# A change to a kernel

A Trainium2 kernel in Tile for eight cores. Each change is traced through the code before it is run; then its result is given, and at the end why.

## The inputs

From the reference program:

~~~python
kernel_name = 'mk_seq_postln_d1_jaxref_r4_6c9aba'
~~~

The reference program's inputs, by name, type and shape, before any split over the cores:

~~~text
L0_attn_x: bfloat16 [1, 4096, 256]
L0_attn_Wq: bfloat16 [256, 256]
L0_attn_bq: bfloat16 [256]
L0_attn_Wk: bfloat16 [256, 64]
L0_attn_bk: bfloat16 [64]
L0_attn_Wv: bfloat16 [256, 64]
L0_attn_bv: bfloat16 [64]
L0_attn_Wo: bfloat16 [256, 256]
L0_attn_bo: bfloat16 [256]
L0_ffn_W_r: bfloat16 [256, 256]
L0_ffn_W_k: bfloat16 [256, 256]
L0_ffn_W_v: bfloat16 [256, 256]
L0_ffn_mu_r: bfloat16 [256]
L0_ffn_mu_k: bfloat16 [256]
~~~

## The kernel

This version passes the check below.

~~~python
from concourse import bass, mybir
from concourse.libnrt import PhysicalAddress, get_dma_mask_from_physical, logical_to_physical_core_id
from concourse.masks import make_identity
BF = mybir.dt.bfloat16
F32 = mybir.dt.float32
ACT = mybir.ActivationFunctionType
ALU = mybir.AluOpType
ENG = mybir.EngineType
NEG = -1.0e30
def input_shard_spec():
    return {}
def kernel(tc, ins, outs):
    nc = tc.nc
    x = ins["L0_attn_x"]
    out = outs[0]
    groups = [list(range(8))]
    with (
        tc.sbuf_pool(name="const", bufs=1) as cp,
        tc.sbuf_pool(name="work", bufs=2) as wp,
        tc.psum_pool(name="ps_s", bufs=2) as ps_s,
        tc.psum_pool(name="ps_a", bufs=2) as ps_a,
        tc.psum_pool(name="ps_t", bufs=1) as ps_t,
        tc.psum_pool(name="ps_o", bufs=1) as ps_o,
    ):
        junk = cp.tile([128, 512], BF, name="junk")
        nc.vector.memset(junk[:], 0.0)
        brow = cp.tile([128, 704], BF, name="brow")
        nc.vector.memset(brow[:], 0.0)
        pid = nc.sync.partition_id()
        x_sb = cp.tile([128, 5, 256], BF, name="x_sb")
        wq = cp.tile([128, 2, 256], BF, name="wq")
        wk = cp.tile([128, 2, 64], BF, name="wk")
        wv = cp.tile([128, 2, 64], BF, name="wv")
        wo = cp.tile([128, 2, 256], BF, name="wo")
        wr = cp.tile([128, 2, 256], BF, name="wr")
        wkf = cp.tile([128, 2, 256], BF, name="wkf")
        wvf = cp.tile([128, 2, 256], BF, name="wvf")
        vm = cp.tile([16, 128], BF, name="vm")
        dummy = cp.tile([128, 1], F32, name="dummy")
        def kxn(ap):
            return ap.rearrange("(o p) n -> p o n", p=128)
        def xrows(start, n):
            return x[0, bass.ds(start, n), :].rearrange("(t p) c -> p t c", p=128)
        nc.vector.memset(vm[:], 0.0)
        nc.scalar.dma_start(wk[:], kxn(ins["L0_attn_Wk"][:, :]))
        nc.scalar.dma_start(wq[:], kxn(ins["L0_attn_Wq"][:, :]))
        nc.scalar.activation(dummy[:], junk[:, 0:1], ACT.Exp)
        braw = cp.tile([1, 320], BF, name="braw")
        nc.gpsimd.dma_start(braw[:, 0:256], ins["L0_attn_bq"][:].unsqueeze(0))
        nc.gpsimd.dma_start(braw[:, 256:320], ins["L0_attn_bk"][:].unsqueeze(0))
        nc.sync.dma_start(x_sb[:, 1:3, :], xrows(pid * 512, 256))
        nc.sync.dma_start(x_sb[:, 0:1, :], xrows((pid * 512 + 3968) % 4096, 128))
        nc.sync.dma_start(x_sb[:, 3:5, :], xrows(pid * 512 + 256, 256))
        nc.sync.dma_start(wv[:], kxn(ins["L0_attn_Wv"][:, :]))
        nc.sync.dma_start(brow[0:1, 384:448], ins["L0_attn_bv"][:].unsqueeze(0))
        nc.sync.dma_start(wr[:], kxn(ins["L0_ffn_W_r"][:, :]))
        nc.sync.dma_start(vm[0:2, :], ins["L0_ffn_mu_r"][:].rearrange("(o p) -> o p", p=128))
        nc.sync.dma_start(vm[2:4, :], ins["L0_ffn_mu_k"][:].rearrange("(o p) -> o p", p=128))
        nc.sync.dma_start(wo[:], kxn(ins["L0_attn_Wo"][:, :]))
        nc.sync.dma_start(brow[0:1, 448:704], ins["L0_attn_bo"][:].unsqueeze(0))
        nc.sync.dma_start(wkf[:], kxn(ins["L0_ffn_W_k"][:, :]))
        nc.sync.dma_start(wvf[:], kxn(ins["L0_ffn_W_v"][:, :]))
        ident = cp.tile([128, 128], BF, name="ident")
        make_identity(nc, ident[:])
        row0 = cp.tile([128, 512], BF, name="row0")
        nc.gpsimd.memset(row0[:], 0.0)
        nc.gpsimd.memset(row0[0:1, :], 1.0)
        gm = cp.tile([128, 4], F32, name="gm")
        nc.gpsimd.memset(gm[:], 1.0)
        for hf in range(2):
            sl = gm[64 * hf : 64 * hf + 64, :]
            nc.gpsimd.affine_select(out=sl, in_=sl, compare_op=ALU.is_ge, fill=0.0,
                                    base=0, pattern=[[-16, 4]], channel_multiplier=1)
            nc.gpsimd.affine_select(out=sl, in_=sl, compare_op=ALU.is_ge, fill=0.0,
                                    base=15, pattern=[[16, 4]], channel_multiplier=-1)
        mm = cp.tile([128, 64], BF, name="mm")
        mx = cp.tile([128, 64], BF, name="mx")
        lm = cp.tile([128, 2, 128], BF, name="lm")
        lx = cp.tile([128, 2, 128], BF, name="lx")
        nc.gpsimd.memset(mm[:], 0.0)
        nc.gpsimd.memset(mx[:], 0.0)
        nc.gpsimd.memset(lm[:], 0.0)
        for hf in range(2):
            rows = slice(64 * hf, 64 * hf + 64)
            nc.gpsimd.affine_select(out=mm[rows, :], in_=mm[rows, :], compare_op=ALU.is_ge, fill=NEG,
                                    base=0, pattern=[[1, 64]], channel_multiplier=-1)
            nc.gpsimd.affine_select(out=mx[rows, :], in_=mx[rows, :], compare_op=ALU.is_gt, fill=NEG,
                                    base=0, pattern=[[-1, 64]], channel_multiplier=1)
            nc.gpsimd.memset(mm[64 * hf : 64 * hf + 1, :], NEG)
            for k in range(2):
                idr = ident[rows, 64 * hf : 64 * hf + 64]
                nc.vector.tensor_copy(lm[rows, k, 64:128], idr)
                nc.vector.tensor_copy(lx[rows, k, 0:64], idr)
                nc.vector.tensor_copy(lx[rows, k, 64:128], idr)
                nc.vector.memset(lm[64 * hf : 64 * hf + 1, k, 64:128], 0.0)
        tbl = cp.tile([128, 2, 8], F32, name="tbl")
        nc.gpsimd.memset(tbl[:], 0.0)
        nc.gpsimd.memset(tbl[:, 0, 0:1], 1.0)
        nc.gpsimd.memset(tbl[:, 1, 1:8], 1.0)
        ppid = nc.gpsimd.partition_id()
        core = cp.tile([128, 2], F32, name="core")
        nc.gpsimd.tensor_copy(core[:], tbl[:, :, bass.ds(ppid, 1)].rearrange("p a b -> p (a b)"))
        for hf in range(2):
            row = slice(64 * hf, 64 * hf + 1)
            nc.gpsimd.tensor_scalar(lm[row, 1, 0:64], lm[row, 1, 0:64], core[row, 0:1], None, op0=ALU.add)
            nc.gpsimd.tensor_scalar(lx[row, 1, :], lx[row, 1, :], core[row, 0:1], None, op0=ALU.max)
        nhalf = cp.tile([128, 1], F32, name="nhalf")
        nc.gpsimd.memset(nhalf[:], -0.5)
        nc.vector.tensor_copy(brow[0:1, 256:384].rearrange("a (g e d) -> a g e d", g=4, e=2),
                              braw[:, 256:320].rearrange("a (g d) -> a g d", g=4).unsqueeze(2).to_broadcast([1, 4, 2, 16]))
        nc.vector.tensor_copy(brow[0:1, 0:256].rearrange("a (j g r) -> a g j r", j=2, g=4),
                              braw[:, 0:256].rearrange("a (g j r) -> a g j r", g=4, j=2))
        wk2 = cp.tile([128, 2, 4, 2, 16], BF, name="wk2")
        for e in range(2):
            nc.vector.tensor_copy(wk2[:, :, :, e, :], wk[:].rearrange("p o (g d) -> p o g d", g=4))
        wq2 = cp.tile([128, 2, 2, 4, 32], BF, name="wq2")
        for o in range(2):
            nc.vector.tensor_copy(wq2[:, o].rearrange("p j g r -> p g j r"),
                                  wq[:, o, :].rearrange("p (g j r) -> p g j r", g=4, j=2))
        xT = cp.tile([128, 2, 640], BF, name="xT")
        kr = cp.tile([128, 640], BF, name="kr")
        k4 = cp.tile([128, 4, 640], BF, name="k4")
        qT = cp.tile([128, 2, 514], BF, name="qT")
        vv = cp.tile([128, 9, 4, 17], BF, name="vv")
        nc.gpsimd.memset(vv[:, :, :, 16:17], 1.0)
        starts = [0, 128, 256, 384, 512, 64, 192, 320, 448]
        muc = cp.tile([128, 8], F32, name="muc")
        o_sb = cp.tile([128, 5, 256], BF, name="o_sb")
        rl = cp.tile([128, 5, 16], F32, name="rl")
        zT = cp.tile([128, 2, 514], BF, name="zT")
        z_sb = cp.tile([128, 5, 256], BF, name="z_sb")
        mine = cp.tile([128, 4, 256], BF, name="mine")
        every = cp.tile([128, 7, 4, 256], BF, name="every")
        outv = out[0].rearrange("(r t p) f -> t p r f", r=8, t=4)
        def warm(n):
            s = ps_s.tile([128, 1024], F32, name="s", tag="s")
            for i in range(n):
                nc.tensor.matmul(s[:, 0:512], lhsT=junk[:, 0:128], rhs=junk[:], start=True, stop=True)
        def columns(dst, src, n):
            pc = ps_a.tile([128, 16], BF, name="pc", tag="a")
            nc.tensor.transpose(pc[:], src[:], ident[0:16, 0:16])
            nc.vector.tensor_copy(dst, pc[:, 0:n])
        def xt(t, eng):
            pt = ps_t.tile([128, 2, 128], BF, name="pt", tag="t")
            for o in range(2):
                nc.tensor.transpose(pt[:, o, :], x_sb[:, t, 128 * o : 128 * o + 128], ident[:])
            dst = xT[:, :, 128 * t : 128 * t + 128]
            if eng == "v":
                nc.vector.tensor_copy(dst, pt[:])
            else:
                nc.scalar.copy(dst, pt[:])
        def kproj(t0, t1):
            c0, c1 = 128 * t0, 128 * t1
            pk = ps_a.tile([128, 512], F32, name="pk", tag="a")
            for o in range(2):
                nc.tensor.matmul(pk[:, 0 : c1 - c0], lhsT=wk2[:, o].rearrange("p g e d -> p (g e d)"),
                                 rhs=xT[:, o, c0:c1], start=(o == 0), stop=False)
            nc.tensor.matmul(pk[:, 0 : c1 - c0], lhsT=brow[:, 256:384], rhs=row0[:, 0 : c1 - c0], start=False, stop=True)
            nc.scalar.copy(kr[:, c0:c1], pk[:, 0 : c1 - c0])
            for i in range(4):
                nc.vector.tensor_scalar(k4[:, i, c0:c1], kr[:, c0:c1], gm[:, i : i + 1], None, op0=ALU.mult)
        def qproj(t0, t1, jj):
            c1 = 128 * t1
            q0 = max(128 * t0, 127)
            n = c1 - q0
            pq = ps_a.tile([128, 512], F32, name="pq", tag="a")
            for o in range(2):
                nc.tensor.matmul(pq[:, 0:n], lhsT=wq2[:, o, jj].rearrange("p g r -> p (g r)"),
                                 rhs=xT[:, o, q0:c1], start=(o == 0), stop=False)
            nc.tensor.matmul(pq[:, 0:n], lhsT=brow[:, 128 * jj : 128 * jj + 128], rhs=row0[:, 0:n], start=False, stop=True)
            skip = 128 - q0 if q0 < 128 else 0
            nc.vector.tensor_copy(qT[:, jj, q0 + skip - 128 : c1 - 128], pq[:, skip:n])
            if skip:
                nc.vector.tensor_copy(qT[:, jj, 512:513], pq[:, 0:1])
        def vproj(w0, w1):
            pv = ps_a.tile([128, 5, 64], F32, name="pv", tag="a")
            for w in range(w0, w1):
                for o in range(2):
                    nc.tensor.matmul(pv[:, w - w0, :], lhsT=xT[:, o, starts[w] : starts[w] + 128], rhs=wv[:, o, :],
                                     start=(w == w0 and o == 0), stop=False, skip_group_check=True)
            n = w1 - w0
            nc.tensor.matmul(pv[:, 0:n, :], lhsT=row0[:, 0:128], rhs=brow[:, 384:448].unsqueeze(1).to_broadcast([128, n, 64]),
                             start=False, stop=True, skip_group_check=True)
            nc.vector.tensor_copy(vv[:, w0:w1, :, 0:16], pv[:, 0:n, :].rearrange("p w (g d) -> p w g d", g=4))
        def head(v, jj):
            return 4 * (v // 2) + 2 * jj + v % 2
        probs = {}
        def scores(p, kind, fill=0):
            s = ps_s.tile([128, 1024], F32, name="s", tag="s")
            if kind == 2:
                l, m = lx[:, 1 if p == 0 else 0, :], mx
            else:
                l, m = lm[:, 1 if p + kind == 0 else 0, :], mm
            for _ in range(fill + 1):
                for hf in range(2):
                    rows = slice(64 * hf, 64 * hf + 64)
                    nc.tensor.matmul(s[:, 512 * hf : 512 * hf + 512], lhsT=l[rows],
                                     rhs=m[rows, :].unsqueeze(1).to_broadcast([64, 8, 64]),
                                     start=True, stop=False, skip_group_check=True)
            for i in range(4):
                for hf in range(2):
                    rows = slice(64 * hf, 64 * hf + 64)
                    c = 512 * hf + 128 * i
                    for par in range(2) if kind == 2 else (kind,):
                        b = 2 * p + par
                        if kind == 2:
                            dst, k0, n = s[64 * par : 64 * par + 64, c : c + 128], 64 * b, 64
                        else:
                            dst, k0, n = s[:, c : c + 128], 64 + 64 * b, 128
                        nc.tensor.matmul(dst, lhsT=k4[rows, i, k0 : k0 + n], rhs=qT[rows, :, 64 * b : 64 * b + 64],
                                         start=False, stop=(i == 3), skip_group_check=True)
            pr = wp.tile([128, 1024], BF, name=f"p{kind}", tag=f"p{kind}")
            nc.scalar.activation(pr[:], s[:], ACT.Exp, scale=0.25)
            probs[p, kind] = pr
        def values_main(p):
            po = ps_o.tile([128, 16, 17], F32, name="po", tag="o")
            probs[p, "o"] = po
            for v in range(8):
                for jj in range(2):
                    c = 128 * v + 64 * jj
                    for par in range(2):
                        win = (5 + p) if par == 0 else p + 1
                        nc.tensor.matmul(po[64 * par : 64 * par + 64, head(v, jj), :], lhsT=probs[p, par][:, c : c + 64],
                                         rhs=vv[:, win, v // 2, :], start=(v == 0 and jj == 0), stop=False,
                                         skip_group_check=True)
        def values_extra(p):
            po = probs[p, "o"]
            for v in range(8):
                for jj in range(2):
                    c = 128 * v + 64 * jj
                    for par in range(2):
                        q = slice(64 * par, 64 * par + 64)
                        nc.tensor.matmul(po[q, head(v, jj), :], lhsT=probs[p, 2][q, c : c + 64], rhs=vv[q, p, v // 2, :],
                                         start=False, stop=(v == 7 and jj == 1), skip_group_check=True)
            normalize(p + 1, po, 128)
        def normalize(t, po, n):
            nc.vector.reciprocal(rl[0:n, t, :], po[0:n, :, 16])
            nc.vector.tensor_tensor(
                o_sb[0:n, t, :].rearrange("p (h d) -> p h d", h=16), po[0:n, :, 0:16],
                rl[0:n, t, :].unsqueeze(2).to_broadcast([n, 16, 16]), op=ALU.mult)
        def scores_halo():
            s = ps_s.tile([128, 2, 512], F32, name="s", tag="s")
            for i in range(4):
                for hf in range(2):
                    rows = slice(64 * hf, 64 * hf + 64)
                    nc.tensor.matmul(s[:, hf, 2 * i : 2 * i + 2], lhsT=k4[rows, i, 0:128], rhs=qT[rows, :, 512:513],
                                     start=(i == 0), stop=(i == 3), skip_group_check=True)
            ph = wp.tile([128, 2, 8], BF, name="ph", tag="ph")
            nc.scalar.activation(ph[:], s[:, :, 0:8], ACT.Exp, scale=0.25)
            probs["halo"] = ph
        def values_halo():
            ph = probs["halo"]
            po = ps_o.tile([128, 16, 17], F32, name="po", tag="o")
            for v in range(8):
                for jj in range(2):
                    c = 2 * (v % 4) + jj
                    nc.tensor.matmul(po[0:1, head(v, jj), :], lhsT=ph[:, v // 4, c : c + 1],
                                     rhs=vv[:, 0, v // 2, :], start=(v == 0 and jj == 0), stop=(v == 7 and jj == 1),
                                     skip_group_check=True)
            normalize(0, po, 1)
        def layernorm(dst, src, n):
            st = wp.tile([128, 6], F32, name="st", tag="st")
            mv = wp.tile([128, 2], F32, name="mv", tag="mv")
            ve = wp.tile([128, 2], F32, name="ve", tag="ve")
            nc.vector.bn_stats(st[0:n, :], src)
            nc.vector.bn_aggr(mv[0:n, :], st[0:n, :])
            nc.vector.tensor_scalar(ve[0:n, 0:1], mv[0:n, 1:2], 1e-5, None, op0=ALU.add)
            nc.gpsimd.tensor_tensor(ve[0:n, 1:2], ve[0:n, 0:1], nhalf[0:n, :], op=ALU.pow)
            return lambda: nc.vector.tensor_scalar(dst, src, mv[0:n, 0:1], ve[0:n, 1:2], op0=ALU.subtract, op1=ALU.mult)
        pend = {}
        def rows_of(t):
            return 1 if t == 0 else 128
        def o_transpose(t):
            n = rows_of(t)
            pt = ps_t.tile([128, 2, 128], BF, name="pot", tag="t")
            for o in range(2):
                nc.tensor.transpose(pt[:, o, 0:n], o_sb[0:n, t, 128 * o : 128 * o + 128], ident[0:n, 0:n])
            oT = wp.tile([128, 2, 128], BF, name="oT", tag="oT")
            nc.scalar.copy(oT[:, :, 0:n], pt[:, :, 0:n])
            pend["oT", t] = oT
        def project_out(t):
            n, oT = rows_of(t), pend["oT", t]
            y = ps_a.tile([128, 256], F32, name="y", tag="a")
            xs = slice(127, 128) if t == 0 else slice(0, 128)
            nc.tensor.matmul(y[0:n, :], lhsT=ident[:, xs], rhs=x_sb[:, t, :], start=True, stop=False)
            nc.tensor.matmul(y[0:n, :], lhsT=row0[:, 0:n], rhs=brow[:, 448:704], start=False, stop=False)
            for o in range(2):
                nc.tensor.matmul(y[0:n, :], lhsT=oT[:, o, 0:n], rhs=wo[:, o, :], start=False, stop=(o == 1))
            pend["z", t] = layernorm(z_sb[0:n, t, :], y[0:n, :], n)
        def z_apply(t):
            pend["z", t]()
        def z_transpose(t):
            n = rows_of(t)
            pz = ps_t.tile([128, 2, 128], BF, name="pz", tag="t")
            for o in range(2):
                nc.tensor.transpose(pz[:, o, 0:n], z_sb[0:n, t, 128 * o : 128 * o + 128], ident[0:n, 0:n])
            if t == 0:
                nc.vector.tensor_scalar(zT[:, :, 0:1], pz[:, :, 0:1], core[:, 1:2], None, op0=ALU.mult)
            else:
                nc.vector.tensor_copy(zT[:, :, 128 * t - 127 : 128 * t + 1], pz[:])
        wT = {}
        def ffn_weight(name):
            w = {"r": wr, "k": wkf, "v": wvf}[name]
            pw = ps_a.tile([128, 2, 256], BF, name="pw", tag="a")
            for co in range(2):
                for do in range(2):
                    nc.tensor.transpose(pw[:, co, 128 * do : 128 * do + 128],
                                        w[:, do, 128 * co : 128 * co + 128], ident[:])
            wt = cp.tile([128, 2, 256], BF, name=f"w{name}T")
            if name == "v":
                nc.vector.tensor_scalar(wt[:], pw[:], 0.5, None, op0=ALU.mult)
                wT["v"] = wt
                return
            nc.vector.tensor_copy(wt[:], pw[:])
            i = 0 if name == "r" else 2
            for s in range(2):
                ws = cp.tile([128, 2, 256], BF, name=f"w{name}T{s}")
                for co in range(2):
                    c = 4 * s + i + co
                    nc.vector.tensor_scalar(ws[:, co, :], wt[:, co, :], muc[:, c : c + 1], None, op0=ALU.mult)
                wT[name, s] = ws
        def zs(t, s, o):
            c = 128 * t - 127 - s
            return zT[:, o, c : c + 128]
        def ffn_k(t):
            pk = ps_t.tile([128, 2, 128], F32, name="pkf", tag="t")
            for m in range(2):
                for s in range(2):
                    for o in range(2):
                        nc.tensor.matmul(pk[:, m, :], lhsT=wT["k", s][:, o, 128 * m : 128 * m + 128], rhs=zs(t, s, o),
                                         start=(m == 0 and s == 0 and o == 0), stop=(m == 1 and s == 1 and o == 1),
                                         skip_group_check=True)
            kl = wp.tile([128, 2, 128], BF, name="kl", tag="kl")
            nc.scalar.activation(kl[:], pk[:], ACT.Relu)
            ka = wp.tile([128, 2, 128], BF, name="ka", tag="ka")
            nc.vector.tensor_tensor(ka[:], kl[:], kl[:], op=ALU.mult)
            pend["ka", t] = ka
        def ffn_r(t):
            pr = ps_a.tile([128, 256], F32, name="pr", tag="a")
            for s in range(2):
                for o in range(2):
                    nc.tensor.matmul(pr[:], lhsT=zs(t, s, o), rhs=wT["r", s][:, o, :],
                                     start=(s == 0 and o == 0), stop=(s == 1 and o == 1))
            th = wp.tile([128, 256], F32, name="th", tag="th")
            nc.scalar.activation(th[:], pr[:], ACT.Tanh, scale=0.5)
            pend["th", t] = th
        def ffn_v(t):
            ka = pend["ka", t]
            pv = ps_a.tile([128, 256], F32, name="pvf", tag="a")
            for m in range(2):
                nc.tensor.matmul(pv[:], lhsT=ka[:, m, :], rhs=wT["v"][:, m, :], start=(m == 0), stop=(m == 1))
            gt = wp.tile([128, 256], F32, name="gt", tag="gt")
            nc.vector.scalar_tensor_tensor(gt[:], pend["th", t][:], 1.0, pv[:], op0=ALU.add, op1=ALU.mult)
            u = wp.tile([128, 256], F32, name="u", tag="u")
            nc.vector.tensor_tensor(u[:], gt[:], z_sb[:, t, :], op=ALU.add)
            pend["out", t] = layernorm(mine[:, t - 1, :], u[:], 128)
        def out_apply(t):
            pend["out", t]()
        def send(cc, t):
            for arm in tc.SwitchCoreId([ENG.Pool, ENG.SP], n=256):
                rank = arm.logical % 8
                if rank:
                    dst = logical_to_physical_core_id(arm.logical - rank, arm.node_id_4, trn_type="TRN2")
                    pa = PhysicalAddress.from_phys(dst, node_id=arm.node_id_4)
                    cc.remote_dma(every[:, rank - 1, t, :], mine[:, t, :], remote_sem=cc.sems[t], pid=pa.pnc,
                                  routing_id=pa.rid, dma_engine_mask=get_dma_mask_from_physical(arm.pa.phys, dst))
                else:
                    if t == 0:
                        cc.wait_entry_barrier(synchronizes=[every[:]])
                    inc = 0
                    for r in range(1, 8):
                        src = logical_to_physical_core_id(arm.logical + r, arm.node_id_4, trn_type="TRN2")
                        inc += bin(get_dma_mask_from_physical(src, arm.pa.phys)).count("1")
                    cc.wait_inc(cc.sems[t], inc, acquire=[every[:, :, t, :]])
                    nc.sync.dma_start(outv[t][:, 0, :], mine[:, t, :])
                    nc.sync.dma_start(outv[t][:, 1:8, :], every[:, :, t, :])
        with (
            tc.collective(replica_groups=groups, shared_outs=[every[:]], sems=4) as cc,
            tc.manual_schedule(engines={ENG.PE, ENG.Activation, ENG.DVE, ENG.Pool}),
        ):
            warm(7)
            xt(1, "v")
            warm(1)
            xt(0, "s")
            kproj(0, 2)
            qproj(0, 2, 0)
            qproj(0, 2, 1)
            scores(0, 0, fill=2)
            vproj(0, 2)
            xt(2, "v")
            vproj(5, 6)
            scores(0, 1, fill=1)
            xt(3, "s")
            xt(4, "v")
            scores(0, 2)
            kproj(2, 5)
            values_main(0)
            qproj(2, 5, 0)
            qproj(2, 5, 1)
            values_extra(0)
            scores(1, 0)
            vproj(2, 5)
            vproj(6, 9)
            scores_halo()
            o_transpose(1)
            scores(1, 1)
            columns(muc[:, 0:4], vm, 4)
            nc.vector.tensor_scalar(muc[:, 4:8], muc[:, 0:4], -1.0, 1.0, op0=ALU.mult, op1=ALU.add)
            project_out(1)
            values_halo()
            scores(1, 2)
            values_main(1)
            o_transpose(0)
            z_apply(1)
            values_extra(1)
            ffn_weight("k")
            project_out(0)
            scores(2, 0)
            z_transpose(1)
            o_transpose(2)
            scores(2, 1)
            z_apply(0)
            ffn_weight("r")
            project_out(2)
            scores(2, 2)
            z_transpose(0)
            values_main(2)
            ffn_weight("v")
            z_apply(2)
            values_extra(2)
            scores(3, 0)
            ffn_k(1)
            ffn_r(1)
            z_transpose(2)
            o_transpose(3)
            scores(3, 1)
            ffn_v(1)
            project_out(3)
            scores(3, 2)
            ffn_k(2)
            ffn_r(2)
            values_main(3)
            z_apply(3)
            out_apply(1)
            values_extra(3)
            ffn_v(2)
            send(cc, 0)
            z_transpose(3)
            o_transpose(4)
            ffn_k(3)
            out_apply(2)
            project_out(4)
            ffn_r(3)
            send(cc, 1)
            ffn_v(3)
            z_apply(4)
            z_transpose(4)
            ffn_k(4)
            out_apply(3)
            ffn_r(4)
            send(cc, 2)
            ffn_v(4)
            out_apply(4)
            send(cc, 3)
~~~

## The check

Each version is built for the chip and then run in the instruction-level simulator with its race detector on. The run must end, and the outputs must be finite and agree with the reference within bounds. A version can fail by a data race, a semaphore race, a deadlock, NaN or inf, wrong values, a read of memory that it has not written, or a refusal by the build. The simulator fills memory that was never written with NaN and refuses most reads of bytes that still belong to an earlier tile. Tile gives a tile its slot at its first write; tiles of one tag take their slots in the order in which the code first writes them, while other ready work may be reordered; a deadlock over slots is found when the kernel is built. The race detector takes semaphore waits and drains, with what follows from them, as order. Queue order serves between TensorE's matmuls and transposes, except in the row-tile case below; on another engine it does not order a compute instruction's write after an earlier compute instruction's read, whatever the distance. It also counts as data races, when nothing orders them, two engines on one PSUM bank and 32-partition quadrant, reads included; two matmuls from different row tiles of one tiling mode into one bank and quadrant; and two Pool instructions in which different Q7 cores both read or both write the same 16 partitions, the cores being counted from each operand's start partition. A wait on an engine's compute instruction covers its earlier compute instructions. Most reads of SBUF or PSUM bytes last written under another tensor's name are refused, padding included.

## Change 1, to the kernel above

~~~diff
--- before.py
+++ after.py
@@ -21,12 +21,10 @@
         tc.psum_pool(name="ps_a", bufs=2) as ps_a,
         tc.psum_pool(name="ps_t", bufs=1) as ps_t,
         tc.psum_pool(name="ps_o", bufs=1) as ps_o,
+        tc.manual_schedule(engines={ENG.PE, ENG.Activation, ENG.DVE, ENG.Pool}),
     ):
-        junk = cp.tile([128, 512], BF, name="junk")
-        nc.vector.memset(junk[:], 0.0)
+        braw = cp.tile([1, 320], BF, name="braw")
         brow = cp.tile([128, 704], BF, name="brow")
-        nc.vector.memset(brow[:], 0.0)
-        pid = nc.sync.partition_id()
         x_sb = cp.tile([128, 5, 256], BF, name="x_sb")
         wq = cp.tile([128, 2, 256], BF, name="wq")
         wk = cp.tile([128, 2, 64], BF, name="wk")
@@ -36,93 +34,25 @@
         wkf = cp.tile([128, 2, 256], BF, name="wkf")
         wvf = cp.tile([128, 2, 256], BF, name="wvf")
         vm = cp.tile([16, 128], BF, name="vm")
+        junk = cp.tile([128, 128], BF, name="junk")
         dummy = cp.tile([128, 1], F32, name="dummy")
-        def kxn(ap):
-            return ap.rearrange("(o p) n -> p o n", p=128)
-        def xrows(start, n):
-            return x[0, bass.ds(start, n), :].rearrange("(t p) c -> p t c", p=128)
-        nc.vector.memset(vm[:], 0.0)
-        nc.scalar.dma_start(wk[:], kxn(ins["L0_attn_Wk"][:, :]))
-        nc.scalar.dma_start(wq[:], kxn(ins["L0_attn_Wq"][:, :]))
-        nc.scalar.activation(dummy[:], junk[:, 0:1], ACT.Exp)
-        braw = cp.tile([1, 320], BF, name="braw")
-        nc.gpsimd.dma_start(braw[:, 0:256], ins["L0_attn_bq"][:].unsqueeze(0))
-        nc.gpsimd.dma_start(braw[:, 256:320], ins["L0_attn_bk"][:].unsqueeze(0))
-        nc.sync.dma_start(x_sb[:, 1:3, :], xrows(pid * 512, 256))
-        nc.sync.dma_start(x_sb[:, 0:1, :], xrows((pid * 512 + 3968) % 4096, 128))
-        nc.sync.dma_start(x_sb[:, 3:5, :], xrows(pid * 512 + 256, 256))
-        nc.sync.dma_start(wv[:], kxn(ins["L0_attn_Wv"][:, :]))
-        nc.sync.dma_start(brow[0:1, 384:448], ins["L0_attn_bv"][:].unsqueeze(0))
-        nc.sync.dma_start(wr[:], kxn(ins["L0_ffn_W_r"][:, :]))
-        nc.sync.dma_start(vm[0:2, :], ins["L0_ffn_mu_r"][:].rearrange("(o p) -> o p", p=128))
-        nc.sync.dma_start(vm[2:4, :], ins["L0_ffn_mu_k"][:].rearrange("(o p) -> o p", p=128))
-        nc.sync.dma_start(wo[:], kxn(ins["L0_attn_Wo"][:, :]))
-        nc.sync.dma_start(brow[0:1, 448:704], ins["L0_attn_bo"][:].unsqueeze(0))
-        nc.sync.dma_start(wkf[:], kxn(ins["L0_ffn_W_k"][:, :]))
-        nc.sync.dma_start(wvf[:], kxn(ins["L0_ffn_W_v"][:, :]))
         ident = cp.tile([128, 128], BF, name="ident")
-        make_identity(nc, ident[:])
-        row0 = cp.tile([128, 512], BF, name="row0")
-        nc.gpsimd.memset(row0[:], 0.0)
-        nc.gpsimd.memset(row0[0:1, :], 1.0)
+        row0 = cp.tile([128, 128], BF, name="row0")
+        nhalf = cp.tile([128, 1], F32, name="nhalf")
         gm = cp.tile([128, 4], F32, name="gm")
-        nc.gpsimd.memset(gm[:], 1.0)
-        for hf in range(2):
-            sl = gm[64 * hf : 64 * hf + 64, :]
-            nc.gpsimd.affine_select(out=sl, in_=sl, compare_op=ALU.is_ge, fill=0.0,
-                                    base=0, pattern=[[-16, 4]], channel_multiplier=1)
-            nc.gpsimd.affine_select(out=sl, in_=sl, compare_op=ALU.is_ge, fill=0.0,
-                                    base=15, pattern=[[16, 4]], channel_multiplier=-1)
         mm = cp.tile([128, 64], BF, name="mm")
         mx = cp.tile([128, 64], BF, name="mx")
         lm = cp.tile([128, 2, 128], BF, name="lm")
         lx = cp.tile([128, 2, 128], BF, name="lx")
-        nc.gpsimd.memset(mm[:], 0.0)
-        nc.gpsimd.memset(mx[:], 0.0)
-        nc.gpsimd.memset(lm[:], 0.0)
-        for hf in range(2):
-            rows = slice(64 * hf, 64 * hf + 64)
-            nc.gpsimd.affine_select(out=mm[rows, :], in_=mm[rows, :], compare_op=ALU.is_ge, fill=NEG,
-                                    base=0, pattern=[[1, 64]], channel_multiplier=-1)
-            nc.gpsimd.affine_select(out=mx[rows, :], in_=mx[rows, :], compare_op=ALU.is_gt, fill=NEG,
-                                    base=0, pattern=[[-1, 64]], channel_multiplier=1)
-            nc.gpsimd.memset(mm[64 * hf : 64 * hf + 1, :], NEG)
-            for k in range(2):
-                idr = ident[rows, 64 * hf : 64 * hf + 64]
-                nc.vector.tensor_copy(lm[rows, k, 64:128], idr)
-                nc.vector.tensor_copy(lx[rows, k, 0:64], idr)
-                nc.vector.tensor_copy(lx[rows, k, 64:128], idr)
-                nc.vector.memset(lm[64 * hf : 64 * hf + 1, k, 64:128], 0.0)
         tbl = cp.tile([128, 2, 8], F32, name="tbl")
-        nc.gpsimd.memset(tbl[:], 0.0)
-        nc.gpsimd.memset(tbl[:, 0, 0:1], 1.0)
-        nc.gpsimd.memset(tbl[:, 1, 1:8], 1.0)
-        ppid = nc.gpsimd.partition_id()
         core = cp.tile([128, 2], F32, name="core")
-        nc.gpsimd.tensor_copy(core[:], tbl[:, :, bass.ds(ppid, 1)].rearrange("p a b -> p (a b)"))
-        for hf in range(2):
-            row = slice(64 * hf, 64 * hf + 1)
-            nc.gpsimd.tensor_scalar(lm[row, 1, 0:64], lm[row, 1, 0:64], core[row, 0:1], None, op0=ALU.add)
-            nc.gpsimd.tensor_scalar(lx[row, 1, :], lx[row, 1, :], core[row, 0:1], None, op0=ALU.max)
-        nhalf = cp.tile([128, 1], F32, name="nhalf")
-        nc.gpsimd.memset(nhalf[:], -0.5)
-        nc.vector.tensor_copy(brow[0:1, 256:384].rearrange("a (g e d) -> a g e d", g=4, e=2),
-                              braw[:, 256:320].rearrange("a (g d) -> a g d", g=4).unsqueeze(2).to_broadcast([1, 4, 2, 16]))
-        nc.vector.tensor_copy(brow[0:1, 0:256].rearrange("a (j g r) -> a g j r", j=2, g=4),
-                              braw[:, 0:256].rearrange("a (g j r) -> a g j r", g=4, j=2))
         wk2 = cp.tile([128, 2, 4, 2, 16], BF, name="wk2")
-        for e in range(2):
-            nc.vector.tensor_copy(wk2[:, :, :, e, :], wk[:].rearrange("p o (g d) -> p o g d", g=4))
         wq2 = cp.tile([128, 2, 2, 4, 32], BF, name="wq2")
-        for o in range(2):
-            nc.vector.tensor_copy(wq2[:, o].rearrange("p j g r -> p g j r"),
-                                  wq[:, o, :].rearrange("p (g j r) -> p g j r", g=4, j=2))
         xT = cp.tile([128, 2, 640], BF, name="xT")
         kr = cp.tile([128, 640], BF, name="kr")
         k4 = cp.tile([128, 4, 640], BF, name="k4")
         qT = cp.tile([128, 2, 514], BF, name="qT")
         vv = cp.tile([128, 9, 4, 17], BF, name="vv")
-        nc.gpsimd.memset(vv[:, :, :, 16:17], 1.0)
         starts = [0, 128, 256, 384, 512, 64, 192, 320, 448]
         muc = cp.tile([128, 8], F32, name="muc")
         o_sb = cp.tile([128, 5, 256], BF, name="o_sb")
@@ -132,34 +62,110 @@
         mine = cp.tile([128, 4, 256], BF, name="mine")
         every = cp.tile([128, 7, 4, 256], BF, name="every")
         outv = out[0].rearrange("(r t p) f -> t p r f", r=8, t=4)
-        def warm(n):
-            s = ps_s.tile([128, 1024], F32, name="s", tag="s")
+        def kxn(ap):
+            return ap.rearrange("(o p) n -> p o n", p=128)
+        def xrows(start, n):
+            return x[0, bass.ds(start, n), :].rearrange("(t p) c -> p t c", p=128)
+        pid = nc.sync.partition_id()
+        nc.scalar.dma_start(wk[:], kxn(ins["L0_attn_Wk"][:, :]))
+        nc.scalar.dma_start(wq[:], kxn(ins["L0_attn_Wq"][:, :]))
+        nc.sync.dma_start(x_sb[:, 1:3, :], xrows(pid * 512, 256))
+        nc.sync.dma_start(x_sb[:, 0:1, :], xrows((pid * 512 + 3968) % 4096, 128))
+        nc.sync.dma_start(x_sb[:, 3:5, :], xrows(pid * 512 + 256, 256))
+        nc.sync.dma_start(wv[:], kxn(ins["L0_attn_Wv"][:, :]))
+        nc.sync.dma_start(wkf[:], kxn(ins["L0_ffn_W_k"][:, :]))
+        nc.sync.dma_start(wo[:], kxn(ins["L0_attn_Wo"][:, :]))
+        nc.sync.dma_start(wr[:], kxn(ins["L0_ffn_W_r"][:, :]))
+        nc.sync.dma_start(wvf[:], kxn(ins["L0_ffn_W_v"][:, :]))
+        nc.gpsimd.dma_start(braw[:, 0:256], ins["L0_attn_bq"][:].unsqueeze(0))
+        nc.gpsimd.dma_start(braw[:, 256:320], ins["L0_attn_bk"][:].unsqueeze(0))
+        nc.vector.memset(junk[:], 0.0)
+        nc.scalar.activation(dummy[:], junk[:, 0:1], ACT.Exp)
+        nc.vector.memset(ident[:], 0.0)
+        nc.vector.memset(mm[:], 0.0)
+        nc.gpsimd.affine_select(out=ident[:], in_=ident[:], compare_op=ALU.not_equal, fill=1.0,
+                                base=0, pattern=[[-1, 128]], channel_multiplier=1)
+        for hf in range(2):
+            rows = slice(64 * hf, 64 * hf + 64)
+            nc.gpsimd.affine_select(out=mm[rows, :], in_=mm[rows, :], compare_op=ALU.is_ge, fill=NEG,
+                                    base=0, pattern=[[1, 64]], channel_multiplier=-1)
+        nc.vector.memset(brow[:], 0.0)
+        nc.vector.memset(row0[:], 0.0)
+        nc.vector.memset(row0[0:1, :], 1.0)
+        nc.vector.memset(lm[:], 0.0)
+        nc.vector.memset(tbl[:], 0.0)
+        nc.vector.memset(tbl[:, 0, 0:1], 1.0)
+        nc.vector.memset(tbl[:, 1, 1:8], 1.0)
+        nc.vector.memset(nhalf[:], -0.5)
+        nc.vector.memset(vv[:, :, :, 16:17], 1.0)
+        nc.vector.memset(vm[:], 0.0)
+        for e in range(2):
+            nc.vector.tensor_copy(wk2[:, :, :, e, :], wk[:].rearrange("p o (g d) -> p o g d", g=4))
+        for o in range(2):
+            nc.vector.tensor_copy(wq2[:, o].rearrange("p j g r -> p g j r"),
+                                  wq[:, o, :].rearrange("p (g j r) -> p g j r", g=4, j=2))
+        for hf in range(2):
+            rows = slice(64 * hf, 64 * hf + 64)
+            idr = ident[rows, 64 * hf : 64 * hf + 64]
+            nc.vector.tensor_copy(lm[rows, :, 64:128], idr.unsqueeze(1).to_broadcast([64, 2, 64]))
+            nc.vector.tensor_copy(lx[rows].rearrange("p a (b c) -> p (a b) c", b=2),
+                                  idr.unsqueeze(1).to_broadcast([64, 4, 64]))
+        nc.vector.tensor_reduce(gm[:], ident[:].rearrange("p (h i d) -> p i h d", h=2, i=4), axis=mybir.AxisListType.XY,
+                                op=ALU.add)
+        nc.vector.tensor_scalar(mx[:], mm[:], -1.0, NEG, op0=ALU.mult, op1=ALU.add)
+        for hf in range(2):
+            nc.vector.memset(lm[64 * hf : 64 * hf + 1, :, 64:128], 0.0)
+            nc.vector.memset(mm[64 * hf : 64 * hf + 1, :], NEG)
+        nc.vector.tensor_copy(brow[0:1, 256:384].rearrange("a (g e d) -> a g e d", g=4, e=2),
+                              braw[:, 256:320].rearrange("a (g d) -> a g d", g=4).unsqueeze(2).to_broadcast([1, 4, 2, 16]))
+        nc.vector.tensor_copy(brow[0:1, 0:256].rearrange("a (j g r) -> a g j r", j=2, g=4),
+                              braw[:, 0:256].rearrange("a (g j r) -> a g j r", g=4, j=2))
+        ppid = nc.gpsimd.partition_id()
+        nc.gpsimd.tensor_copy(core[:], tbl[:, :, bass.ds(ppid, 1)].rearrange("p a b -> p (a b)"))
+        for hf in range(2):
+            row = slice(64 * hf, 64 * hf + 1)
+            nc.gpsimd.tensor_copy(lm[row, 1, 0:64], core[row, 0:1].to_broadcast([1, 64]))
+            nc.gpsimd.tensor_copy(lx[row, 1, :].rearrange("p (b c) -> p b c", b=2)[:, :, 1:64],
+                                  core[row, 0:1].unsqueeze(1).to_broadcast([1, 2, 63]))
+        nc.gpsimd.dma_start(brow[0:1, 384:448], ins["L0_attn_bv"][:].unsqueeze(0))
+        nc.gpsimd.dma_start(vm[0:2, :], ins["L0_ffn_mu_r"][:].rearrange("(o p) -> o p", p=128))
+        nc.gpsimd.dma_start(vm[2:4, :], ins["L0_ffn_mu_k"][:].rearrange("(o p) -> o p", p=128))
+        nc.gpsimd.dma_start(brow[0:1, 448:704], ins["L0_attn_bo"][:].unsqueeze(0))
+        filled = []
+        po_now = [ps_o.tile([128, 512], F32, name="po", tag="o")]
+        def fill(n):
             for i in range(n):
-                nc.tensor.matmul(s[:, 0:512], lhsT=junk[:, 0:128], rhs=junk[:], start=True, stop=True)
+                nc.tensor.matmul(po_now[0][:, 272:512], lhsT=junk[:], rhs=junk[:, 0:1].to_broadcast([128, 240]),
+                                 start=not filled, stop=False, skip_group_check=True)
+                filled.append(1)
         def columns(dst, src, n):
             pc = ps_a.tile([128, 16], BF, name="pc", tag="a")
             nc.tensor.transpose(pc[:], src[:], ident[0:16, 0:16])
             nc.vector.tensor_copy(dst, pc[:, 0:n])
+        def copy(eng, dst, src):
+            if eng == "v":
+                nc.vector.tensor_copy(dst, src)
+            else:
+                nc.scalar.copy(dst, src)
         def xt(t, eng):
             pt = ps_t.tile([128, 2, 128], BF, name="pt", tag="t")
             for o in range(2):
                 nc.tensor.transpose(pt[:, o, :], x_sb[:, t, 128 * o : 128 * o + 128], ident[:])
             dst = xT[:, :, 128 * t : 128 * t + 128]
-            if eng == "v":
-                nc.vector.tensor_copy(dst, pt[:])
-            else:
-                nc.scalar.copy(dst, pt[:])
-        def kproj(t0, t1):
+            copy(eng, dst, pt[:])
+        def kproj(t0, t1, eng):
             c0, c1 = 128 * t0, 128 * t1
             pk = ps_a.tile([128, 512], F32, name="pk", tag="a")
             for o in range(2):
                 nc.tensor.matmul(pk[:, 0 : c1 - c0], lhsT=wk2[:, o].rearrange("p g e d -> p (g e d)"),
                                  rhs=xT[:, o, c0:c1], start=(o == 0), stop=False)
-            nc.tensor.matmul(pk[:, 0 : c1 - c0], lhsT=brow[:, 256:384], rhs=row0[:, 0 : c1 - c0], start=False, stop=True)
-            nc.scalar.copy(kr[:, c0:c1], pk[:, 0 : c1 - c0])
-            for i in range(4):
+            nc.tensor.matmul(pk[:, 0 : c1 - c0], lhsT=brow[:, 256:384], rhs=row0[:, 0:1].to_broadcast([128, c1 - c0]), start=False, stop=True)
+            copy(eng, kr[:, c0:c1], pk[:, 0 : c1 - c0])
+        def kmask(t0, t1, which=range(4)):
+            c0, c1 = 128 * t0, 128 * t1
+            for i in which:
                 nc.vector.tensor_scalar(k4[:, i, c0:c1], kr[:, c0:c1], gm[:, i : i + 1], None, op0=ALU.mult)
-        def qproj(t0, t1, jj):
+        def qproj(t0, t1, jj, eng):
             c1 = 128 * t1
             q0 = max(128 * t0, 127)
             n = c1 - q0
@@ -167,11 +173,11 @@
             for o in range(2):
                 nc.tensor.matmul(pq[:, 0:n], lhsT=wq2[:, o, jj].rearrange("p g r -> p (g r)"),
                                  rhs=xT[:, o, q0:c1], start=(o == 0), stop=False)
-            nc.tensor.matmul(pq[:, 0:n], lhsT=brow[:, 128 * jj : 128 * jj + 128], rhs=row0[:, 0:n], start=False, stop=True)
+            nc.tensor.matmul(pq[:, 0:n], lhsT=brow[:, 128 * jj : 128 * jj + 128], rhs=row0[:, 0:1].to_broadcast([128, n]), start=False, stop=True)
             skip = 128 - q0 if q0 < 128 else 0
-            nc.vector.tensor_copy(qT[:, jj, q0 + skip - 128 : c1 - 128], pq[:, skip:n])
+            copy(eng, qT[:, jj, q0 + skip - 128 : c1 - 128], pq[:, skip:n])
             if skip:
-                nc.vector.tensor_copy(qT[:, jj, 512:513], pq[:, 0:1])
+                copy(eng, qT[:, jj, 512:513], pq[:, 0:1])
         def vproj(w0, w1):
             pv = ps_a.tile([128, 5, 64], F32, name="pv", tag="a")
             for w in range(w0, w1):
@@ -185,18 +191,18 @@
         def head(v, jj):
             return 4 * (v // 2) + 2 * jj + v % 2
         probs = {}
-        def scores(p, kind, fill=0):
+        def scores(p, kind, fill_n=0):
             s = ps_s.tile([128, 1024], F32, name="s", tag="s")
             if kind == 2:
                 l, m = lx[:, 1 if p == 0 else 0, :], mx
             else:
                 l, m = lm[:, 1 if p + kind == 0 else 0, :], mm
-            for _ in range(fill + 1):
-                for hf in range(2):
-                    rows = slice(64 * hf, 64 * hf + 64)
-                    nc.tensor.matmul(s[:, 512 * hf : 512 * hf + 512], lhsT=l[rows],
-                                     rhs=m[rows, :].unsqueeze(1).to_broadcast([64, 8, 64]),
-                                     start=True, stop=False, skip_group_check=True)
+            for hf in range(2):
+                rows = slice(64 * hf, 64 * hf + 64)
+                nc.tensor.matmul(s[:, 512 * hf : 512 * hf + 512], lhsT=l[rows],
+                                 rhs=m[rows, :].unsqueeze(1).to_broadcast([64, 8, 64]),
+                                 start=True, stop=False, skip_group_check=True)
+            fill(fill_n)
             for i in range(4):
                 for hf in range(2):
                     rows = slice(64 * hf, 64 * hf + 64)
@@ -213,7 +219,8 @@
             nc.scalar.activation(pr[:], s[:], ACT.Exp, scale=0.25)
             probs[p, kind] = pr
         def values_main(p):
-            po = ps_o.tile([128, 16, 17], F32, name="po", tag="o")
+            po_now[0] = ps_o.tile([128, 512], F32, name="po", tag="o")
+            po = po_now[0][:, 0:272].rearrange("p (h d) -> p h d", h=16)
             probs[p, "o"] = po
             for v in range(8):
                 for jj in range(2):
@@ -250,7 +257,8 @@
             probs["halo"] = ph
         def values_halo():
             ph = probs["halo"]
-            po = ps_o.tile([128, 16, 17], F32, name="po", tag="o")
+            po_now[0] = ps_o.tile([128, 512], F32, name="po", tag="o")
+            po = po_now[0][:, 0:272].rearrange("p (h d) -> p h d", h=16)
             for v in range(8):
                 for jj in range(2):
                     c = 2 * (v % 4) + jj
@@ -258,15 +266,19 @@
                                      rhs=vv[:, 0, v // 2, :], start=(v == 0 and jj == 0), stop=(v == 7 and jj == 1),
                                      skip_group_check=True)
             normalize(0, po, 1)
-        def layernorm(dst, src, n):
+        def layernorm(dst, src, n, eng="v"):
             st = wp.tile([128, 6], F32, name="st", tag="st")
             mv = wp.tile([128, 2], F32, name="mv", tag="mv")
             ve = wp.tile([128, 2], F32, name="ve", tag="ve")
             nc.vector.bn_stats(st[0:n, :], src)
             nc.vector.bn_aggr(mv[0:n, :], st[0:n, :])
-            nc.vector.tensor_scalar(ve[0:n, 0:1], mv[0:n, 1:2], 1e-5, None, op0=ALU.add)
-            nc.gpsimd.tensor_tensor(ve[0:n, 1:2], ve[0:n, 0:1], nhalf[0:n, :], op=ALU.pow)
-            return lambda: nc.vector.tensor_scalar(dst, src, mv[0:n, 0:1], ve[0:n, 1:2], op0=ALU.subtract, op1=ALU.mult)
+            nc.vector.tensor_scalar(ve[0:n, 1:2], mv[0:n, 1:2], 1e-5, None, op0=ALU.add)
+            nc.gpsimd.tensor_tensor(ve[0:n, 0:1], ve[0:n, 1:2], nhalf[0:n, :], op=ALU.pow)
+            if eng == "v":
+                return lambda: nc.vector.tensor_scalar(dst, src, mv[0:n, 0:1], ve[0:n, 0:1], op0=ALU.subtract,
+                                                       op1=ALU.mult)
+            nc.vector.scalar_tensor_tensor(ve[0:n, 1:2], mv[0:n, 0:1], -1.0, ve[0:n, 0:1], op0=ALU.mult, op1=ALU.mult)
+            return lambda: nc.scalar.activation(dst, src, ACT.Identity, scale=ve[0:n, 0:1], bias=ve[0:n, 1:2])
         pend = {}
         def rows_of(t):
             return 1 if t == 0 else 128
@@ -299,7 +311,7 @@
             else:
                 nc.vector.tensor_copy(zT[:, :, 128 * t - 127 : 128 * t + 1], pz[:])
         wT = {}
-        def ffn_weight(name):
+        def ffn_weight(name, eng):
             w = {"r": wr, "k": wkf, "v": wvf}[name]
             pw = ps_a.tile([128, 2, 256], BF, name="pw", tag="a")
             for co in range(2):
@@ -308,17 +320,19 @@
                                         w[:, do, 128 * co : 128 * co + 128], ident[:])
             wt = cp.tile([128, 2, 256], BF, name=f"w{name}T")
             if name == "v":
-                nc.vector.tensor_scalar(wt[:], pw[:], 0.5, None, op0=ALU.mult)
-                wT["v"] = wt
-                return
-            nc.vector.tensor_copy(wt[:], pw[:])
-            i = 0 if name == "r" else 2
-            for s in range(2):
-                ws = cp.tile([128, 2, 256], BF, name=f"w{name}T{s}")
-                for co in range(2):
-                    c = 4 * s + i + co
-                    nc.vector.tensor_scalar(ws[:, co, :], wt[:, co, :], muc[:, c : c + 1], None, op0=ALU.mult)
-                wT[name, s] = ws
+                if eng == "v":
+                    nc.vector.tensor_scalar(wt[:], pw[:], 0.5, None, op0=ALU.mult)
+                else:
+                    nc.scalar.activation(wt[:], pw[:], ACT.Copy, scale=0.5)
+            else:
+                copy(eng, wt[:], pw[:])
+            wT[name] = wt
+        def ffn_scale(name, s, eng):
+            ws = cp.tile([128, 2, 256], BF, name=f"w{name}T{s}")
+            for co in range(2):
+                c = 4 * s + (0 if name == "r" else 2) + co
+                eng.tensor_scalar(ws[:, co, :], wT[name][:, co, :], muc[:, c : c + 1], None, op0=ALU.mult)
+            wT[name, s] = ws
         def zs(t, s, o):
             c = 128 * t - 127 - s
             return zT[:, o, c : c + 128]
@@ -352,7 +366,7 @@
             gt = wp.tile([128, 256], F32, name="gt", tag="gt")
             nc.vector.scalar_tensor_tensor(gt[:], pend["th", t][:], 1.0, pv[:], op0=ALU.add, op1=ALU.mult)
             u = wp.tile([128, 256], F32, name="u", tag="u")
-            nc.vector.tensor_tensor(u[:], gt[:], z_sb[:, t, :], op=ALU.add)
+            (nc.gpsimd if t < 4 else nc.vector).tensor_tensor(u[:], gt[:], z_sb[:, t, :], op=ALU.add)
             pend["out", t] = layernorm(mine[:, t - 1, :], u[:], 128)
         def out_apply(t):
             pend["out", t]()
@@ -374,90 +388,95 @@
                     cc.wait_inc(cc.sems[t], inc, acquire=[every[:, :, t, :]])
                     nc.sync.dma_start(outv[t][:, 0, :], mine[:, t, :])
                     nc.sync.dma_start(outv[t][:, 1:8, :], every[:, :, t, :])
-        with (
-            tc.collective(replica_groups=groups, shared_outs=[every[:]], sems=4) as cc,
-            tc.manual_schedule(engines={ENG.PE, ENG.Activation, ENG.DVE, ENG.Pool}),
-        ):
-            warm(7)
-            xt(1, "v")
-            warm(1)
-            xt(0, "s")
-            kproj(0, 2)
-            qproj(0, 2, 0)
-            qproj(0, 2, 1)
-            scores(0, 0, fill=2)
-            vproj(0, 2)
-            xt(2, "v")
-            vproj(5, 6)
-            scores(0, 1, fill=1)
-            xt(3, "s")
-            xt(4, "v")
-            scores(0, 2)
-            kproj(2, 5)
-            values_main(0)
-            qproj(2, 5, 0)
-            qproj(2, 5, 1)
-            values_extra(0)
-            scores(1, 0)
-            vproj(2, 5)
-            vproj(6, 9)
-            scores_halo()
-            o_transpose(1)
-            scores(1, 1)
-            columns(muc[:, 0:4], vm, 4)
-            nc.vector.tensor_scalar(muc[:, 4:8], muc[:, 0:4], -1.0, 1.0, op0=ALU.mult, op1=ALU.add)
-            project_out(1)
-            values_halo()
-            scores(1, 2)
-            values_main(1)
-            o_transpose(0)
-            z_apply(1)
-            values_extra(1)
-            ffn_weight("k")
-            project_out(0)
-            scores(2, 0)
-            z_transpose(1)
-            o_transpose(2)
-            scores(2, 1)
-            z_apply(0)
-            ffn_weight("r")
-            project_out(2)
-            scores(2, 2)
-            z_transpose(0)
-            values_main(2)
-            ffn_weight("v")
-            z_apply(2)
-            values_extra(2)
-            scores(3, 0)
-            ffn_k(1)
-            ffn_r(1)
-            z_transpose(2)
-            o_transpose(3)
-            scores(3, 1)
-            ffn_v(1)
-            project_out(3)
-            scores(3, 2)
-            ffn_k(2)
-            ffn_r(2)
-            values_main(3)
-            z_apply(3)
+        fill(6)
+        fill(6)
+        xt(1, "v")
+        fill(2)
+        xt(0, "s")
+        fill(2)
+        kproj(0, 2, "s")
+        qproj(0, 2, 0, "v")
+        kmask(0, 2)
+        qproj(0, 2, 1, "s")
+        xt(2, "s")
+        scores(0, 0, 5)
+        xt(3, "s")
+        vproj(0, 2)
+        kproj(2, 5, "s")
+        xt(4, "v")
+        scores(0, 1, 1)
+        vproj(5, 6)
+        qproj(2, 5, 0, "v")
+        kmask(2, 5)
+        scores(0, 2)
+        qproj(2, 5, 1, "v")
+        values_main(0)
+        columns(muc[:, 0:4], vm, 4)
+        scores(1, 0)
+        ffn_weight("r", "s")
+        values_extra(0)
+        nc.vector.tensor_scalar(muc[:, 4:8], muc[:, 0:4], -1.0, 1.0, op0=ALU.mult, op1=ALU.add)
+        scores(1, 1)
+        vproj(2, 5)
+        vproj(6, 9)
+        ffn_scale("r", 0, nc.gpsimd)
+        ffn_scale("r", 1, nc.gpsimd)
+        o_transpose(1)
+        scores(1, 2)
+        values_main(1)
+        project_out(1)
+        scores_halo()
+        scores(2, 0)
+        values_extra(1)
+        ffn_weight("k", "s")
+        z_apply(1)
+        o_transpose(2)
+        values_halo()
+        scores(2, 1)
+        z_transpose(1)
+        project_out(2)
+        o_transpose(0)
+        ffn_scale("k", 0, nc.vector)
+        scores(2, 2)
+        values_main(2)
+        project_out(0)
+        z_apply(2)
+        ffn_scale("k", 1, nc.vector)
+        values_extra(2)
+        scores(3, 0)
+        z_apply(0)
+        z_transpose(2)
+        z_transpose(0)
+        ffn_weight("v", "v")
+        o_transpose(3)
+        scores(3, 1)
+        ffn_k(1)
+        ffn_r(1)
+        project_out(3)
+        scores(3, 2)
+        values_main(3)
+        ffn_v(1)
+        z_apply(3)
+        values_extra(3)
+        ffn_k(2)
+        ffn_r(2)
+        z_transpose(3)
+        o_transpose(4)
+        with tc.collective(replica_groups=groups, shared_outs=[every[:]], sems=4) as cc:
+            ffn_v(2)
             out_apply(1)
-            values_extra(3)
-            ffn_v(2)
             send(cc, 0)
-            z_transpose(3)
-            o_transpose(4)
+            project_out(4)
             ffn_k(3)
+            ffn_r(3)
             out_apply(2)
-            project_out(4)
-            ffn_r(3)
+            z_apply(4)
             send(cc, 1)
             ffn_v(3)
-            z_apply(4)
             z_transpose(4)
             ffn_k(4)
+            ffn_r(4)
             out_apply(3)
-            ffn_r(4)
             send(cc, 2)
             ffn_v(4)
             out_apply(4)
~~~

### Trace

1. The diff, hunk by hunk.
 - `tc.manual_schedule(...)` moves to the outer `with`, so the set-up is also in written order on PE, ACT, DVE and Pool.
 - `junk` goes from 512 to 128 columns, and so does `row0`. Tile declarations are gathered at the top.
 - Set-up memsets go from Pool to DVE. `make_identity` becomes memset plus `affine_select(... not_equal, fill=1.0 ...)`. `gm` comes from a `tensor_reduce` of `ident`. `mx` comes from a `tensor_scalar` of `mm`. `lm` and `lx` are built by broadcast copies, and four small loads go to the Pool queue.
 - `warm` becomes `fill`, which writes `po_now[0][:, 272:512]` in the ps_o bank. `po` becomes `[128, 512]` with a view of 272 columns.
 - `kproj` is split into `kproj` and `kmask`; copies get an engine argument; bias operands become `row0[:, 0:1].to_broadcast`.
 - `layernorm` swaps the `ve` columns and gains an unused ACT form. `ffn_weight` is split from `ffn_scale`. `u` goes to Pool for t < 4.
 - The main order changes, and `tc.collective` opens after `o_transpose(4)`.

2. Is `ident` right? It is zeroed on DVE. The pattern value is p - i, zero is kept where that is nonzero, and 1.0 is filled on the diagonal. Pool waits on the DVE write through the tile dependency. Correct.

3. Is `gm` right? `"p (h i d) -> p i h d"` with h=2, i=4 gives d=16. Summing h and d leaves 1 exactly where (p mod 64)//16 equals i. Partition 0 gives i=0, 70 gives 0, 127 gives 3. This equals the two old selects, and the output is F32.

4. `lm` and `lx`. `lm` is zero, then the identity in columns 64:128, then row 0 of each half is zeroed there, and Pool writes `core` into columns 0:64 of k=1. The old code added `core` to zero, so the bytes agree. In `lx[row, 1]`, columns 0 and 64 keep the identity's 1 while 1:64 of each block take `core`. The old max gave the same: all ones for core 0, the identity row otherwise. The rearrange `"p a (b c) -> p (a b) c"` is contiguous, 2×2×64. Closed by equal values.

5. `mx`. The old code filled it directly: zero kept where p > c, NEG elsewhere. The new line is `nc.vector.tensor_scalar(mx[:], mm[:], -1.0, NEG, op0=ALU.mult, op1=ALU.add)`, run before `mm` row 0 is set to NEG. `mm` holds 0 where c >= p and NEG where c < p.
 - For c >= p the result is -0 + NEG = NEG. Good.
 - For c < p it should be 0. Is it? `mm` is BF, so the filled NEG has been rounded to bf16. 2^99 is 6.338253e29, and 1e30 over that is 1.577722. The fraction times 128 is 73.95, which rounds to 74, so bf16 stores 1.578125 × 2^99 = 1.0002556e30 in magnitude.
 - The Trainium skill's pages on VectorE and its scalar operands state that the engine computes in fp32 and that an instruction immediate is fp32 whatever the other dtypes. The add therefore uses -1.0e30, not the bf16 value.
 - The sum is 1.0002556e30 - 1.0e30 = about +2.56e26. It is not zero, and it is finite in the bf16 `mx`.

6. Who reads it? `scores(p, 2)` picks `l, m = lx[...], mx`. The first matmul of each half does `lhsT=l[rows]`, `rhs=m[rows, :]` broadcast to 8×64 columns. Since `lx[:, 0]` is two identities side by side, s[m, c] = mx[m, c]. For p=0 `lx[:, 1]` differs only in row 0, whose `mx` is all NEG.
 - Sample: row 1, column 0 of half 0 on a core other than the group's first: s = +2.56e26 before any key product. The K·Q products added in F32 are tiny beside it.
 - `nc.scalar.activation(pr[:], s[:], ACT.Exp, scale=0.25)` then evaluates exp(6.4e25), which overflows to +inf.
 - On the group's first core, p=0 adds NEG and masks those columns, but at p=1 `lx[:, 0]` is used and the same inf comes.

7. Does anything close this? No later line writes `mx`: the memsets after it go to `lm` and `mm`. The inf probabilities enter `values_extra`, where they multiply `vv` of either sign and the ones column. The sum in column 16 is inf, its reciprocal is 0, and inf times 0 in `normalize` is NaN. The opposite rounding would have given a large negative value and wrong finite output, but 73.95 rounds up.

8. PSUM and slots. `fill` runs only before `values_main(0)` (`scores(0, 0, 5)`, `scores(0, 1, 1)`), so it writes only the first `po`, which is never read. One 2 KiB bank holds `[128, 512]` F32. The banks are ps_s 4, ps_a 2, ps_t 1, ps_o 1: eight.
 - Tag "a", two slots: y1 lives across only `pw` of "k". y2 and y0 are both held, and `z_apply(2)` and `z_apply(0)` come before `ffn_weight("v", "v")`. y3 lives across `pvf` of 1, and y4 across `pr` of 3. No third live tile arises.
 - `mv`/`ve`: LN2 and LN0, then LN3 and out1, out1 and out2, out2 and LN4. Two live at most, each freed by its apply in earlier written order.
 - `po` for p=1, halo, 2 and 3: each normalize is written before the next first write. No slot cycle is found.

9. Producers before readers. `kmask(2, 5)` precedes `scores(1, 0)`, which reads `k4` from column 192. Windows 2 and 6 are made before `values_main(1)`. `muc` is complete before `ffn_scale("r", 0, ...)`. `zT` column 0 is written before `ffn_k(1)`. `vm` is zeroed by DVE before its Pool loads. All are in order.

10. The `ve` swap: DVE writes column 1, Pool reads it and writes column 0, and the apply reads column 0. Consistent. The collective opened inside the manual schedule signals readiness later.

11. Weighing: schedule, slots and the other constants hold under the checks above. The certain fault is the `mx` arithmetic, which leaves +2.56e26 where zero is needed on every schedule. The forecast is that inf appears at the first `scores(·, 2)` exponent and NaN after normalisation.

Verdict before the run: it produces NaN or inf (chance of passing: 4 in 100).

### Result

The version read memory that it had not written, or went out of bounds.

~~~text
concourse.bass_interp.WorkerFailure: Worker process crashed during simulation: 1 (exit code 1), 2 (exit code 1), 3 (exit code 1), 4 (exit code 1), 5 (exit code 1), 6 (exit code 1), 7 (exit code 1), 8 (exit code 1)
Worker 1 raised RuntimeError: Attempt to read data for sbuf tensor xT_139 (id: 31) accessed memory that's partially uninitialized
(The other workers' errors are in this exception's `raised`, and on stderr.)
~~~

## Trying a fix

The message reports a read of `xT_139` (id 31) that meets bytes never written; it names no instruction. `xt(t)` fills columns 128t to 128t+127. The new order writes `kproj(2, 5, "s")` after `xt(1)`, `xt(0)`, `xt(2)` and `xt(3)` but before `xt(4, "v")`. Its matmuls read `xT[:, o, 256:640]`, of which 512:640 is unwritten. A dependency cannot point to a later write, so the change's reordering caused this. The repair must put `xt(4, "v")` first, as the old order did; splitting the projection would add work. The other `xT` readers come after their producers. Separately, step 5's `mx` residue, 2.56e26 from bf16-rounded `mm`, would show next: a comparison with 0.0, multiplied by `NEG`, gives exact zero or `NEG`.

~~~diff
--- before.py
+++ after.py
@@ -113,5 +113,5 @@
         nc.vector.tensor_reduce(gm[:], ident[:].rearrange("p (h i d) -> p i h d", h=2, i=4), axis=mybir.AxisListType.XY,
                                 op=ALU.add)
-        nc.vector.tensor_scalar(mx[:], mm[:], -1.0, NEG, op0=ALU.mult, op1=ALU.add)
+        nc.vector.tensor_scalar(mx[:], mm[:], 0.0, NEG, op0=ALU.is_ge, op1=ALU.mult)
         for hf in range(2):
             nc.vector.memset(lm[64 * hf : 64 * hf + 1, :, 64:128], 0.0)
@@ -403,6 +403,6 @@
         xt(3, "s")
         vproj(0, 2)
+        xt(4, "v")
         kproj(2, 5, "s")
-        xt(4, "v")
         scores(0, 1, 1)
         vproj(5, 6)
~~~

All 640 columns of `xT` are written before `kproj(2, 5, "s")`. The single ps_t slot is freed by each copy, so the swap adds no slot cycle. `mx` becomes `NEG` where `mm` is 0 and a signed zero where `mm` is negative, which removes the overflow. No tile or space is added. The remaining risks are that the comparison must yield 1.0 or 0.0, and that the collective now opens late; both weigh little. Chance of passing: 80 in 100.

The patched version passed the check.

The run confirms that `xt(4, "v")` ahead of `kproj(2, 5, "s")` cures the read of `xT`; the patched version was not run on a chip. The reordered set-up and stages stay. Given up is the place of `kproj(2, 5, "s")` before the last transposes on PE. Splitting that projection at column 512 would also serve. No run tested the `mx` line alone, so its need rests on arithmetic.

## Why change 1 failed

By the check's text, memory must be written before it is read. In Tile a dependency follows the order of the calls. A producer written later cannot supply an earlier read; it waits for that read instead. Before the change, `xt(4, "v")` stood ahead of `kproj(2, 5)`, which protected these columns.

A chip would be harmed too: `kr` and `k4` columns 512:640 would come from old SBUF bytes, and `scores(3, 0)` and `scores(3, 1)` read them (k0 = 448 and 512, n = 128). Not run on a chip.

The trace in hindsight. The forecast was not right: it named inf from `mx`, and the run stopped on another fault. Step 9 decided it and is false: "All are in order" omits `xT` and the call that reads its last block too early. Step 11 is false in "schedule, slots and the other constants hold", since the order fails. It also puts the first failure at the first `scores(·, 2)`; `kproj(2, 5, "s")` stands before that on PE.

Steps 5 to 7 recount correctly: 73.95 rounds to 74, leaving about 2.56e26. No run showed that second fault. The patched version lacks it by the arithmetic: its comparison gives 1.0 or 0.0, so the rounding of `mm` cannot leave a residue. Step 10 notes that the collective signals readiness later; the patched version passed with that placement unchanged.

To carry over. When a change reorders the stage calls of a Tile kernel, hand-scheduled or not, list for each call the exact column range it reads and find the earlier call that writes every part of it, the last block included.
